# A change to a kernel

A Trainium2 kernel in raw Bass. Each change is traced through the code before it is run; then its result is given, and at the end why.

## The inputs

From the reference program:

~~~python
kernel_name = 'mk_recurrent_d2_jaxref_r8_4d73da'
~~~

The reference program's inputs, by name, type and shape:

~~~text
L0_attn_x: float32 [1, 1024, 256]
L0_attn_w_qkv: float32 [256, 768]
L0_attn_w_out: float32 [256, 256]
L0_attn_ln_scale: float32 [16]
L0_attn_ln_bias: float32 [16]
L0_ffn_gate_W_packed: int32 [2048, 128]
L0_ffn_gate_scales: float32 [2048, 8]
L0_ffn_up_W_packed: int32 [2048, 128]
L0_ffn_up_scales: float32 [2048, 8]
L0_ffn_down_W_packed: int32 [256, 1024]
L0_ffn_down_scales: float32 [256, 64]
L1_attn_Wq: float32 [256, 2048]
L1_attn_Wk: float32 [256, 512]
L1_attn_Wv: float32 [256, 512]
L1_attn_Wo: float32 [2048, 256]
L1_attn_bo: float32 [256]
L1_ffn_router_w: float32 [32, 256]
L1_ffn_expert_bias: float32 [32]
L1_ffn_gate_w: float32 [32, 128, 256]
L1_ffn_up_w: float32 [32, 128, 256]
L1_ffn_down_w: float32 [32, 256, 128]
L1_ffn_shared_gate_w: float32 [128, 256]
L1_ffn_shared_up_w: float32 [128, 256]
L1_ffn_shared_down_w: float32 [256, 128]
~~~

## The kernel

This version passes the check below. Parts that the changes do not touch are left out, as marked.

~~~python
from contextlib import ExitStack
import numpy as np
import concourse.bass as bass
from concourse import mybir
ALU = mybir.AluOpType
ACT = mybir.ActivationFunctionType
F32 = mybir.dt.float32
F32R = mybir.dt.float32r
F16 = mybir.dt.float16
I32 = mybir.dt.int32
U32 = mybir.dt.uint32
AX_X = mybir.AxisListType.X
P = 128
TOK = 1024
# ... lines 15 to 17 left out
HALF = 512
# ... lines 19 to 48 left out
NBLK = NE + NOVER
# ... lines 50 to 65 left out
def build_program(nc, x_in, wqkv_in, wout_in, lns_in, lnb_in, packed_in, scales_in,
# ... lines 67 to 70 left out
    with ExitStack() as ctx:
        def sem(name):
            return ctx.enter_context(nc.semaphore(name))
# ... lines 74 to 182 left out
        sin1 = sb("sin1", [P, TOK])
        swap = sb("swap", [P, 2, HALF])
# ... lines 185 to 209 left out
        before = sb("before", [P, P])
# ... lines 211 to 227 left out
            return xn_tok[:, b % NT, :]
        ps = ctx.enter_context(nc.psum_tensor("ps", [P, 8, HALF], F32))
        psf = ps[:, :, :].rearrange("p b n -> p (b n)")
        in_x, in_const, in_wqkv, in_l0c = [sem("in_x0"), sem("in_x1")], sem("in_const"), sem("in_wqkv"), sem("in_l0c")
        in_wout, in_pk, in_l1c = sem("in_wout"), [sem("in_pk0"), sem("in_pk1")], sem("in_l1c")
        in_wqk, in_wo, in_wv = [sem("in_wqk0"), sem("in_wqk1")], [sem("in_wo0"), sem("in_wo1")], sem("in_wv")
        in_router = sem("in_router")
        in_ew = [sem(f"in_ew{g}") for g in range(len(EGROUPS))]
        in_xg = [sem(f"in_xg{i}") for i in range(NT)]
        in_aux = sem("in_aux")
        in_y4 = [sem(f"in_y4{i}") for i in range(YLOADS)]
        y_sent = [sem(f"y_sent{i}") for i in range(YRING)]
        blank_ready, blank_sent = sem("blank_ready"), sem("blank_sent")
        mask_ready, rk_ready, rk_ps, rk_read = sem("mask_ready"), sem("rk_ready"), sem("rk_ps"), sem("rk_read")
        slots_ready, x_sent = sem("slots_ready"), sem("x_sent")
        xg_ps, xg_copied, hT_ps, hT_copied = sem("xg_ps"), sem("xg_copied"), sem("hT_ps"), sem("hT_copied")
        y_copied, ws_hi_ready, ws_ready = sem("y_copied"), sem("ws_hi_ready"), sem("ws_ready")
        pair_ready, fin_ps = sem("pair_ready"), sem("fin_ps")
        vec = sem("vec")
        pool_step = sem("pool_step")
        act_step = sem("act_step")
        consts_ready = sem("consts_ready")
        var_ready, sd_ready, xn_ready = sem("var_ready"), sem("sd_ready"), sem("xn_ready")
        xT_ps, xT_hi_ready, xT_ready = sem("xT_ps"), sem("xT_hi_ready"), sem("xT_ready")
        wqkv_hi_ready, wqkv_ready = sem("wqkv_hi_ready"), sem("wqkv_ready")
        qkv_ps = sem("qkv_ps")
        hvar_ready, hsd_ready = sem("hvar_ready"), sem("hsd_ready")
        qk_ready, stk_hi, stk_ready, stk_ps = sem("qk_ready"), sem("stk_hi"), sem("stk_ready"), sem("stk_ps")
        s0_ps, s0_sq, s0_four, s0_mask = sem("s0_ps"), sem("s0_sq"), sem("s0_four"), sem("s0_mask")
        o0_used, o0_copied, o0_turned, o0_ready = sem("o0_used"), sem("o0_copied"), sem("o0_turned"), sem("o0_ready")
        wout_hi_ready, wout_ready = sem("wout_hi_ready"), sem("wout_ready")
        oT_ps, oT_hi_ready, oT_ready = sem("oT_ps"), sem("oT_hi_ready"), sem("oT_ready")
        so_ps = sem("so_ps")
        qk_split, qk_centred, qk_squared, qk_scaled = (sem("qk_split"), sem("qk_centred"), sem("qk_squared"),
                                                      sem("qk_scaled"))
        qk_var = sem("qk_var")
        nib_ready, dq_ready, w0_ready, w0_hi_ready, w0_lo_ready = (
            sem("nib_ready"), sem("dq_ready"), sem("w0_ready"), sem("w0_hi_ready"), sem("w0_lo_ready"))
        g0_ready = sem("g0_ready")
        stk_k_ready, xn_act_ready = sem("stk_k_ready"), sem("xn_act_ready")
        stk_read_act, stk_read_dve = sem("stk_read_act"), sem("stk_read_dve")
        qk_copied, v0_copied = sem("qk_copied"), sem("v0_copied")
        gu0_ps, gelu_ready, h0_ready, dn0_ps = sem("gu0_ps"), sem("gelu_ready"), sem("h0_ready"), sem("dn0_ps")
        fT_ready, f_ps, fth_ready, x_ready = sem("fT_ready"), sem("f_ps"), sem("fth_ready"), sem("x_ready")
        table_ready = sem("table_ready")
# ... lines 273 to 279 stand in the diff
        cT_ps, cT_read = sem("cT_ps"), sem("cT_read")
        wo_hi_ready, wo_ready = sem("wo_hi_ready"), sem("wo_ready")
        s_ps, s_added = sem("s_ps"), sem("s_added")
        lgT_ps, lgT_copied = sem("lgT_ps"), sem("lgT_copied")
        rw_hi_ready, rw_ready, lg_ps, lg_read = sem("rw_hi_ready"), sem("rw_ready"), sem("lg_ps"), sem("lg_read")
        sp_a, sp_b = sem("sp_a"), sem("sp_b")
        gu1_ps, clip_ready, silu_ready, h1_ready, dn1_ps = (
            sem("gu1_ps"), sem("clip_ready"), sem("silu_ready"), sem("h1_ready"), sem("dn1_ps"))
        out_sent = sem("out_sent")
        block = ctx.enter_context(nc.Block())
        @block.sync
        def _(sp):
            def to_all(v, n):
                return v.rearrange("(a n) -> a n", a=1).to_broadcast((P, n))
            for i in range(2):
                sp.dma_start(x_tok[:, 4 * i:4 * i + 4, :], x_in[i * HALF:(i + 1) * HALF, :].rearrange("(t p) d -> p t d", p=P))\
                    .then_inc(in_x[i], 16)
            sp.dma_start(ident[:], ident_in).then_inc(in_const, 16)
            sp.dma_start(wqkv[:], wqkv_in.rearrange("(p c) n -> p c n", c=NC)).then_inc(in_wqkv, 16)
            for J in range(NJ):
                if J >= 2:
                    sp.wait_ge(w0_ready, J - 1)
                b = J % 2
                sp.dma_start(pk[:, b], packed_in[J]).then_inc(in_pk[b], 16)
                sp.dma_start(pks[:, b], scales_in[J]).then_inc(in_pk[b], 16)
                if J == 1:
                    sp.dma_start(rope0[:], rope0_in).then_inc(in_l0c, 16)
                    sp.dma_start(lns[:, 0, :], to_all(lns_in, D0)).then_inc(in_l0c, 16)
                    sp.dma_start(lns[:, 1, :], to_all(lnb_in, D0)).then_inc(in_l0c, 16)
                    sp.dma_start(wout[:], wout_in.rearrange("(c p) n -> p c n", p=P)).then_inc(in_wout, 16)
            sp.wait_ge(blank_ready, 1)
            sp.dma_start(xg_dram.rearrange("(b p) d -> p b d", p=P),
                         blank[:].rearrange("p (a d) -> p a d", a=1).to_broadcast((P, NBLK, ROW))).then_inc(blank_sent, 16)
            sp.wait_ge(x_ready, NT)
            for n in range(2):
                sp.dma_start(wqk[:, n], wqk_in[n]).then_inc(in_wqk[n], 16)
            sp.dma_start(rw[:], rw_in).then_inc(in_router, 16)
            sp.dma_start(ebias[:], to_all(eb_in, NE)).then_inc(in_router, 16)
            sp.dma_start(iota[:], iota_in).then_inc(in_router, 16)
            sp.dma_start(wv, wv_in.rearrange("(p c) n -> p c n", c=NC)).then_inc(in_wv, 16)
            sp.dma_start(cos1[:], cos1_in).then_inc(in_l1c, 16)
            sp.dma_start(sin1[:], sin1_in).then_inc(in_l1c, 16)
            sp.dma_start(dist[:], dist_in).then_inc(in_l1c, 16)
            sp.dma_start(bo[:], to_all(bo_in, D)).then_inc(in_l1c, 16)
            def load_experts(g):
                u = slice(*EGROUPS[g])
# ... lines 326 to 340 left out
            sp.wait_ge(pj_rot, 2 * len(PROJ))
# ... lines 342 to 368 left out
        def _(pe):
# ... lines 370 to 381 left out
            def qkv0():
                pe.wait_ge(wqkv_ready, 1)
                for t in range(NT):
# ... lines 385 to 389 left out
                    tk = slice(t * P, (t + 1) * P)
                    for o, cols in ((ps[:, b, :], slice(0, 2 * D)), (ps[:, b + 1, 0:D], slice(2 * D, 3 * D))):
                        for c in range(NC):
                            last = mm3(o, xT_hi[:, c, tk], xT_lo[:, c, tk], wqkv_hi[:, c, cols], wqkv_lo[:, c, cols],
# ... lines 394 to 417 left out
            def scores0(n):
# ... lines 419 to 423 left out
                for h, j, a, e, at in score_spans(n):
                    rows = slice(64 * (h % 2), 64 * (h % 2) + STK)
# ... lines 426 to 450 left out
            def project_out0():
# ... lines 452 to 460 left out
                for t in range(NT):
                    if t >= 2:
                        pe.wait_ge(x_ready, t - 1)
                    tk = slice(t * P, (t + 1) * P)
                    for c in range(NC):
                        last = mm3(ps[:, 4 + t % 2, 0:D], oT_hi[:, c, tk], oT_lo[:, c, tk], wout_hi[:, c], wout_lo[:, c],
                                   c == 0, c == NC - 1)
                    last.then_inc(so_ps, 1)
            def gate_up(s, w_hi, w_lo, done):
                half = s % 2
                tk = slice(half * HALF, (half + 1) * HALF)
                for m in range(2):
                    for c in range(NC):
                        last = mm3(ps[:, 2 * (s % 2) + m, :], w_hi(m, c), w_lo(m, c), xT_hi[:, c, tk],
                                   xT_lo[:, c, tk], c == 0, c == NC - 1)
# ... lines 476 to 519 left out
            def values1(t):
# ... lines 521 to 524 left out
                tk = slice(t * P, (t + 1) * P)
                for c in range(NC):
                    last = mm3(ps[:, 4 + t % 2, :], xT_hi[:, c, tk], xT_lo[:, c, tk], wv_hi[:, c], wv_lo[:, c],
                               c == 0, c == NC - 1)
                last.then_inc(v_ps, 1)
            def side_slot():
                n = side[0]
                side[0] += 1
                if n >= 2:
                    name, a, b = SIDE[n - 2]
                    if name == "project":
                        pe.wait_ge(pj_cos, 2 * a + b + 1)
# ... lines 537 to 548 left out
            def project(n, half):
# ... lines 550 to 553 left out
                tk = slice(half * HALF, (half + 1) * HALF)
                for c in range(NC):
                    last = mm3(o, wqk_hi[:, n % 2, c], wqk_lo[:, n % 2, c], xT_hi[:, c, tk], xT_lo[:, c, tk],
                               c == 0, c == NC - 1)
                last.then_inc(pj_ps, 1)
            def scores1(h, j):
                n = h * NT + j
                if j == 0:
                    pe.wait_ge(parts_ready, part_of["project", PROJ.index(("q", h)), 1] + 1)
# ... lines 563 to 566 left out
                kk = slice(j * P, (j + 1) * P)
                for a, e in spans((NT - j) * P):
                    qq = slice(j * P + a, j * P + e)
# ... lines 570 to 592 left out
            def project_out1(m, t):
# ... lines 594 to 597 left out
                tk = slice(t * P, (t + 1) * P)
                for i in range(PAIR):
                    last = mm3(o[:, 0:D], cT_hi[:, i, tk], cT_lo[:, i, tk], wo_hi[:, i], wo_lo[:, i], i == 0, i == PAIR - 1)
                last.then_inc(s_ps, 1)
            def logits(_, half):
                pe.wait_ge(rw_ready, 1)
                o = side_slot()
                tk = slice(half * HALF, (half + 1) * HALF)
                for c in range(NC):
                    last = mm3(o[0:NE, :], rw_hi[:, c], rw_lo[:, c], xT_hi[:, c, tk], xT_lo[:, c, tk], c == 0, c == NC - 1)
# ... lines 608 to 639 left out
            def gate_up1(b):
# ... lines 641 to 657 left out
                else:
                    pe.wait_ge(ws_ready, 1)
                    tk = slice((b - NBLK) * P, (b - NBLK + 1) * P)
                    for c in range(NC):
                        cc = slice(c * P, (c + 1) * P)
                        last = mm3(o, xT_hi[:, c, tk], xT_lo[:, c, tk], ws_hi[:, :, cc], ws_lo[:, :, cc], c == 0, c == NC - 1)
# ... lines 664 to 679 left out
            def moe(s):
# ... lines 681 to 699 left out
            for step in STEPS1:
                {"project": project, "scores": scores1, "context": context, "turn": turn_context, "values": values1,
                 "moe": moe, "out": project_out1, "logits": logits, "turn_logits": turn_logits, "ranks": ranks}[step[0]](*step[1:])
            for s in range(MOE_EARLY, NSTEP + 2):
                moe(s)
# ... lines 705 to 707 left out
        def _(act):
# ... lines 709 to 716 left out
            def layernorm_hi(layer):
                for k in range(2 * NHALF):
                    half, c = k // NC, k % NC
                    act.wait_ge(xT_ps, 4 * layer + k + 1)
                    act.activation(xT_hi[:, c, half * HALF:(half + 1) * HALF], ps[:, k, :], ACT.Copy)\
                        .then_inc(xT_hi_ready, 1)
            def collect_f(n_dn, dn_done, fT):
                act.wait_ge(dn_done, n_dn)
                for c in range(NC):
                    act.activation(fT[:, c, 0:HALF], ps[:, 4 + 2 * c, :], ACT.Copy).then_inc(fT_ready, 1)
            def high0(J):
# ... lines 728 to 730 left out
                act.activation(w0_hi[:, J % 3], w0[:], ACT.Copy).then_inc(w0_hi_ready, 1)
# ... lines 732 to 735 left out
            act.activation(wqkv_hi[:], wqkv[:], ACT.Copy).then_inc(wqkv_hi_ready, 1)
# ... lines 737 to 739 left out
            for t in range(NT):
                act.wait_ge(qkv_ps, t + 1)
                act.activation(qk_tok[:, t, :], ps[:, 4 + 2 * (t % 2), :], ACT.Copy).then_inc(qk_copied, 1)
# ... lines 743 to 761 left out
            for t in range(NT + 1):
                if t < NT:
# ... lines 764 to 766 left out
                    for m, places in ((0, slice(0, 4, 2)), (1, slice(0, 2))):
                        src = qk_tok[:, t, m * D:(m + 1) * D].rearrange("p (h a d) -> p h a d", h=H0, a=1)
                        act.activation(stack[:, t % 2, m, :, places, :].bitcast(F32R),
                                       src.to_broadcast((P, H0, 2, D0)), ACT.Copy).then_inc(stk_hi, 1)
                if t >= 1:
                    r = t - 1
                    for q in (0, 2):
                        act.wait_ge(stk_ps, 4 * r + q + 1)
                        act.activation((QT, KT)[q // 2][:, 0:4, r * P:(r + 1) * P],
                                       ps[:, q, :].rearrange("p (i n) -> p i n", i=4), ACT.Copy).then_inc(stk_read_act, 1)
                    act.wait_ge(f_ps, t)
                    act.activation(g0_tok[:, r, :], ps[:, 6 + r % 2, 0:D], ACT.Silu, scale=FP16_ONE).then_inc(g0_ready, 1)
            def copy_out0(g):
                act.wait_ge(o0_used, NT * (g + 1))
                if g >= 1:
                    act.wait_ge(o0_turned, g)
                act.activation(o_raw[:], psf[:, 2048 + 1024 * (g % 2):3072 + 1024 * (g % 2)], ACT.Copy)\
                    .then_inc(o0_copied, 1)
            act.wait_ge(stk_ready, NT)
            act.wait_ge(stk_k_ready, NT)
            for n in range(len(UNITS0)):
                R, heads, a, e = UNITS0[n]
                w = e - a
                act.wait_ge(s0_ps, n + 1)
                if R >= RING:
                    act.wait_ge(o0_used, R - RING + 1)
                at = 1024 * (n % 2)
                dst = A0_unit(n)
                if len(heads) == 2:
                    src = psf[:, at:at + 1024].rearrange("p (h n) -> p h n", h=2)[:, :, 0:w]
                else:
                    src = psf[:, at:at + 1024].rearrange("p (b k n) -> p k b n", b=2, k=2)[:, :, :, 0:w]
                    dst = dst.rearrange("p (k b) n -> p k b n", k=2)
                act.activation(dst, src, ACT.Square).then_inc(s0_sq, 1)
                if R >= NT and R % NT == 3 and heads[0] == 0 and a == 0:
                    copy_out0(R // NT - 1)
                if n == 3:
                    act.wait_ge(in_wout, 16)
                    act.activation(wout_hi[:], wout[:], ACT.Copy).then_inc(wout_hi_ready, 1)
            copy_out0(H0 // QUAD - 1)
            for k in range(2 * NHALF):
                half, c = k // NC, k % NC
                act.wait_ge(oT_ps, k + 1)
                act.activation(oT_hi[:, c, half * HALF:(half + 1) * HALF], ps[:, k, :], ACT.Copy).then_inc(oT_hi_ready, 1)
            layernorm_sd(1)
            layernorm_norm(1)
            act.wait_ge(in_router, 48)
            act.activation(rw_hi[:], rw[:], ACT.Copy).then_inc(rw_hi_ready, 1)
            act.wait_ge(in_wv, 16)
            act.activation(wv_hi, wv, ACT.Copy).then_inc(wv_hi_ready, 1)
            def split_wqk(n):
                act.wait_ge(in_wqk[n % 2], 16 * (n // 2 + 1))
                if n >= 2:
                    act.wait_ge(pj_ps, 2 * (n - 1))
                act.activation(wqk_hi[:, n % 2], wqk[:, n % 2], ACT.Copy).then_inc(wqk_hi_ready, 1)
            split_wqk(0)
            split_wqk(1)
            layernorm_hi(1)
            def split_wo(m):
                act.wait_ge(in_wo[m % 2], 16 * (m // 2 + 1))
# ... lines 827 to 832 stand in the diff
                if kind == "q" and hd >= 2:
                    act.wait_ge(s1_ps, NT * (hd - 1))
                if kind == "k" and hd >= 2:
                    act.wait_ge(s1_ps, NT * REP * (hd - 1))
                dst = (q_hi if kind == "q" else k_hi)[:, hd % 2, half * HALF:(half + 1) * HALF]
                act.activation(dst, rot[:, part_of["project", n, half] % 3], ACT.Copy).then_inc(parts_hi, 1)
            def scores(h, j):
                n = h * NT + j
                w = (NT - j) * P
                act.wait_ge(s1_bias, n + 1)
                act.activation(cap[:, n % 2, 0:w], cap[:, n % 2, 0:w], ACT.Tanh, scale=1.0 / (CAP * float(D1) ** 0.5))\
                    .then_inc(act_step, 1)
                act.wait_ge(act_step, n + 1)
                if j == 0 and h >= 2:
                    act.wait_ge(c_ps, 3 * (h - 1))
                act.activation(P1[:, h % 2, OFF[j]:OFF[j] + w], cap[:, n % 2, 0:w], ACT.Exp, scale=CAP)\
                    .then_inc(s1_exp, 1)
            def turn_part(h, half):
                act.wait_ge(cT_read, 2 * h + half + 1)
                if h >= PAIR:
                    act.wait_ge(s_ps, NT * (h // PAIR))
                act.activation(cT_hi[:, h % PAIR, half * HALF:(half + 1) * HALF],
                               rot[:, part_of["turn", h, half] % 3], ACT.Copy).then_inc(parts_hi, 1)
            def router(part):
                if part == 0:
                    act.wait_ge(lg_read, 1)
                    act.activation(r_b[:], r_a[:], ACT.Exp, scale=-1.0).then_inc(sp_a, 1)
                elif part == 1:
                    act.wait_ge(sp_b, 1)
                    act.activation(r_d[:], r_c[:], ACT.Ln).then_inc(sp_a, 1)
                elif part == 2:
                    act.wait_ge(sp_b, 2)
                    act.activation(r_b[:], r_a[:], ACT.Sqrt).then_inc(sp_a, 1)
            def copy_rows(b):
                act.wait_ge(xg_ps, b + 1)
                if b >= 3:
                    act.wait_ge(gu1_ps, b - 2)
                act.activation(xT1[:, b % 3].rearrange("p c n -> p (c n)"), ps[:, b % 2, 0:D], ACT.Copy).then_inc(xg_copied, 1)
            def silu1(b):
                act.wait_ge(clip_ready, b + 1)
                if b >= 2:
                    act.wait_ge(h1_ready, b - 1)
                act.activation(sg[:, b % 2, :], gu[:, b % 2, 0:P], ACT.Silu).then_inc(silu_ready, 1)
            def copy_y(b):
                act.wait_ge(dn1_ps, b + 1)
                if b == 0:
                    act.wait_ge(in_aux, 16)
                if b >= YRING:
                    act.wait_ge(y_sent[b % YRING], 16 * (b // YRING))
                act.activation(y_sb[:, b % YRING, :], ps[:, 6 + b % 2, 0:D], ACT.Identity,
                               scale=aux_s[:, b, 1:2]).then_inc(y_copied, 1)
            def moe(s):
                if s < NBLK:
                    copy_rows(s)
                if s >= 1:
                    silu1(s - 1)
                if 0 <= s - 3 < NBLK:
                    copy_y(s - 3)
                if s == NE + 4:
# ... lines 892 to 899 stand in the diff
                act.wait_ge(fin_ps, t + 1)
                if t >= 4:
                    act.wait_ge(x_ready, NT + t - 3)
                act.activation(mix1_a[:, t % 4, :], ps[:, 6 + t % 2, 0:D], ACT.Silu).then_inc(fth_ready, 1)
        @block.vector
        def _(dve):
            steps = [2]
            def link(ins):
                steps[0] += 1
                ins.then_inc(vec, 1)
                dve.wait_ge(vec, steps[0])
            def rsqrt(sd, var, r, t):
                link(dve.reciprocal(r, sd))
                link(dve.tensor_tensor(t, r, r, ALU.mult))
                link(dve.tensor_tensor(t, t, var, ALU.mult))
                link(dve.tensor_scalar(t, t, -0.5, 1.5, ALU.mult, ALU.add))
                link(dve.tensor_tensor(r, r, t, ALU.mult))
            def layernorm_stats(layer):
                if layer == 0:
                    for t in range(NT):
                        if t % 4 == 0:
                            dve.wait_ge(in_x[t // 4], 16)
                        link(dve.bn_stats(ln_stats[:, t % 2, :], x_tok[:, t, :]))
                        link(dve.bn_aggr(ln_mv[:, t, :], ln_stats[:, t % 2, :]))
                dve.tensor_scalar(ln_var[:], ln_mv[:, :, 1], LN_EPS, None, ALU.add).then_inc(var_ready, 1)
            def tile_stats(t):
                dve.wait_ge(x_ready, t + 1)
                link(dve.bn_stats(ln_stats[:, t % 2, :], x_tok[:, t, :]))
                link(dve.bn_aggr(ln_mv[:, t, :], ln_stats[:, t % 2, :]))
            def layernorm_norm(layer):
                dve.wait_ge(sd_ready, layer + 1)
                rsqrt(ln_sd[:], ln_var[:], ln_r[:], ln_t[:])
                dve.scalar_tensor_tensor(out=ln_t[:], in0=ln_mv[:, :, 0], scalar=-1.0, in1=ln_r[:], op0=ALU.mult,
                                         op1=ALU.mult).then_inc(shift_ready, 1)
                for t in range(NT // 2):
                    dve.tensor_scalar(xn_tok[:, t, :], x_tok[:, t, :], ln_mv[:, t, 0:1], ln_r[:, t:t + 1],
                                      ALU.subtract, ALU.mult).then_inc(xn_ready, 1)
            def layernorm_lo(layer):
                for k in range(2 * NHALF):
                    half, c = k // NC, k % NC
                    dve.wait_ge(xT_hi_ready, 4 * layer + k + 1)
                    tk = slice(half * HALF, (half + 1) * HALF)
                    dve.tensor_tensor(xT_lo[:, c, tk], ps[:, k, :], xT_hi[:, c, tk].bitcast(F32), ALU.subtract)\
                        .then_inc(xT_ready, 1)
            dve.memset(o_raw[:], 0.0)
            dve.memset(blank[:], 0.0).then_inc(vec, 1)
# ... lines 946 to 982 left out
            def centre_tile(t):
# ... lines 984 to 988 left out
                link(dve.tensor_scalar(hm[:, 1, :], hm[:, 0, :], 1.0 / D0, None, ALU.mult))
# ... lines 990 to 995 left out
            def norm_tile(t):
                qd = qk_tok[:, t, :].rearrange("p (h d) -> p h d", **hd)
                rs = hr[:, t, :].rearrange("p (h a) -> p h a", a=1).to_broadcast((P, 2 * H0, D0))
                link(dve.tensor_tensor(qd, qd, rs, ALU.mult))
                dve.tensor_tensor(qd, qd, lns[:, 0:1, :].to_broadcast((P, 2 * H0, D0)), ALU.mult).then_inc(qk_scaled, 1)
            dve.wait_ge(in_l0c, 48)
            for s in range(2 * U0):
# ... lines 1003 to 1005 left out
                dve.scalar_tensor_tensor(out=h0[:, s % 3, :], in0=e0_g[:, s % 3, :], scalar=FP16_ONE,
                                         in1=ps[:, 2 * (s % 2) + 1, :], op0=ALU.mult, op1=ALU.mult).then_inc(h0_ready, 1)
# ... lines 1008 to 1016 left out
                if s == VAR_STEP:
                    dve.wait_ge(qk_var, NT)
                    dve.tensor_scalar(hv[:], hv[:], 1.0 / D0, LN_EPS, ALU.mult, ALU.add).then_inc(hvar_ready, 1)
# ... lines 1020 to 1038 left out
            def read_out0(g):
# ... lines 1040 to 1046 left out
                dve.tensor_tensor(dst, o[:, :, :, 0:D0], o_rden[:].to_broadcast((P, NT, QUAD, D0)), ALU.mult)\
# ... lines 1048 to 1050 left out
            for n in range(len(UNITS0)):
# ... lines 1052 to 1054 left out
                dve.tensor_tensor(a, a, a, ALU.mult).then_inc(s0_four, 1)
                if R >= NT and R % NT == 5 and heads[0] == 0:
                    read_out0(R // NT - 1)
                if n == 3:
                    dve.wait_ge(wout_hi_ready, 1)
                    dve.tensor_tensor(wout_lo[:], wout[:], wout_hi[:].bitcast(F32), ALU.subtract).then_inc(wout_ready, 1)
            read_out0(H0 // QUAD - 1)
            for k in range(2 * NHALF):
                half, c = k // NC, k % NC
                tk = slice(half * HALF, (half + 1) * HALF)
                dve.wait_ge(oT_hi_ready, k + 1)
                dve.tensor_tensor(oT_lo[:, c, tk], ps[:, k, :], oT_hi[:, c, tk].bitcast(F32), ALU.subtract)\
                    .then_inc(oT_ready, 1)
            for t in range(NT):
                dve.wait_ge(so_ps, t + 1)
                if t >= 2:
                    dve.wait_ge(x_ready, t - 1)
                if t == 0:
                    dve.wait_ge(g0_ready, NT)
                dve.tensor_tensor(mix0_b[:, t % 2, :], ps[:, 4 + t % 2, 0:D], g0_tok[:, t, :], ALU.mult).then_inc(mixed, 1)
                if t >= 1:
                    tile_stats(t - 1)
            tile_stats(NT - 1)
            layernorm_stats(1)
            layernorm_norm(1)
            dve.memset(V1[:, :, :, D1:D1 + 1], 1.0)
            layernorm_lo(1)
            def logits(_, half):
                dve.wait_ge(lgT_ps, half + 1)
                dve.tensor_copy(lgT[:, half * HALF:(half + 1) * HALF], ps[0:NE, 6 + side_of["logits", 0, half] % 2, :])\
                    .then_inc(lgT_copied, 1)
            def turn_logits(*_):
                dve.wait_ge(lg_ps, 1)
                o = ps[:, 6 + side_of["turn_logits", 0, 0] % 2, 0:NT * NE]
                link(dve.tensor_copy(lg[:], o.rearrange("p (t e) -> p t e", t=NT)))
                link(dve.tensor_scalar(r_a[:], lg[:], -1.0, None, ALU.mult))
                dve.tensor_tensor(r_a[:], r_a[:], lg[:], ALU.max).then_inc(lg_read, 1)
            def values(t):
                dve.wait_ge(v_ps, t + 1)
                dve.tensor_copy(V1[:, t, :, 0:D1], ps[:, 4 + t % 2, :].rearrange("p (g d) -> p g d", g=G1))\
                    .then_inc(v_read, 1)
            dve.wait_ge(in_l1c, 64)
            dve.memset(ones[:], 1.0).then_inc(mask_ready, 1)
            dve.tensor_scalar(before[:], dist[:, 0:P], 0.0, None, ALU.is_lt).then_inc(mask_ready, 1)
            def project(n, half):
# ... lines 1100 to 1115 stand in the diff
                dve.wait_ge(s1_ps, n + 1)
                if n >= 2:
                    dve.wait_ge(s1_exp, n - 1)
                slope = float(np.float32(2.0) ** np.float32(-(h + 1) * 8.0 / H1))
                dve.scalar_tensor_tensor(out=cap[:, n % 2, 0:w], in0=dist[:, 0:w], scalar=slope,
                                         in1=psf[:, 1024 * (n % 2):1024 * (n % 2) + w], op0=ALU.mult, op1=ALU.add)\
                    .then_inc(s1_bias, 1)
            def context(h, r):
                k = 3 * h + r
                tiles = min(3, NT - 3 * r)
                dve.wait_ge(c_ps, k + 1)
                if k >= 1:
                    dve.wait_ge(c_ready, k)
                if h >= 2 and r == 0:
                    dve.wait_ge(cT_ps, 2 * (h - 1))
                o = ps[:, 4 + k % 2, 0:tiles * (D1 + 1)].rearrange("p (t d) -> p t d", t=tiles)
                link(dve.reciprocal(c_rden[:, 0:tiles], o[:, :, D1:D1 + 1]))
                dve.tensor_tensor(ctx_tok[:, h % 2, 3 * r:3 * r + tiles, :], o[:, :, 0:D1],
                                  c_rden[:, 0:tiles].to_broadcast((P, tiles, D1)), ALU.mult).then_inc(c_ready, 1)
            def turn(h, half):
                k = part_of["turn", h, half]
                dve.wait_ge(cT_ps, 2 * h + half + 1)
                if k >= 3:
                    dve.wait_ge(parts_ready, k - 2)
                dve.tensor_copy(rot[:, k % 3], ps[:, 6 + side_of["turn", h, half] % 2, :]).then_inc(cT_read, 1)
            def add_out(m, t):
                dve.wait_ge(s_ps, NT * m + t + 1)
                if m >= 1 and t == 0:
                    dve.wait_ge(s_added, NT * m)
                dve.tensor_tensor(s_tok[:, t, :], ps[:, 6 + side_of["out", m, t] % 2, 0:D],
                                  bo[:] if m == 0 else s_tok[:, t, :], ALU.add).then_inc(s_added, 1)
            def router(part):
                if part == 0:
                    dve.wait_ge(sp_a, 1)
                    dve.tensor_scalar(r_c[:], r_b[:], 1.0, None, ALU.add).then_inc(sp_b, 1)
                    dve.wait_ge(sp_b, 1)
                    link(dve.tensor_scalar(r_a[:], r_c[:], 1.0, None, ALU.is_equal))
                elif part == 1:
                    dve.wait_ge(sp_a, 2)
                    link(dve.tensor_scalar(r_c[:], r_c[:], -1.0, None, ALU.add))
                    link(dve.tensor_tensor(r_c[:], r_c[:], r_a[:], ALU.add))
                    link(dve.tensor_tensor(r_d[:], r_d[:], r_a[:], ALU.add))
                    link(dve.reciprocal(r_a[:], r_c[:]))
                    link(dve.tensor_tensor(r_d[:], r_d[:], r_b[:], ALU.mult))
                elif part == 2:
                    link(dve.tensor_tensor(r_d[:], r_d[:], r_a[:], ALU.mult))
                    link(dve.tensor_scalar(r_c[:], lg[:], 0.0, None, ALU.max))
                    dve.tensor_tensor(r_a[:], r_d[:], r_c[:], ALU.add).then_inc(sp_b, 1)
                elif part == 3:
# ... lines 1165 to 1168 left out
                    link(dve.tensor_tensor(r_d[:], r_d[:], r_a[:], ALU.mult))
                    link(dve.tensor_tensor(r_d[:], r_d[:], r_b[:], ALU.add))
                    link(dve.tensor_scalar(r_b[:], r_d[:], 0.5, None, ALU.mult))
# ... lines 1172 to 1190 left out
                elif part == 13:
                    dve.wait_ge(rk_ready, 1)
                    link(dve.tensor_tensor(r_d[:], r_m[:], r_b[:], ALU.mult))
# ... lines 1194 to 1196 left out
                    link(dve.tensor_tensor(r_d[:], r_d[:], r_inv[:].to_broadcast((P, NT, NE)), ALU.mult))
# ... lines 1198 to 1204 left out
                elif part == 15:
                    link(dve.tensor_tensor(r_t[:, 4, :], r_t[:, 2, :], r_t[:, 1, :], ALU.subtract))
                    link(dve.tensor_tensor(r_t[:, 4, :], r_t[:, 4, :], iota[:], ALU.subtract))
                    link(dve.tensor_scalar(r_t[:, 5, :], r_t[:, 4, :], float(P), float((NE - 1) * P), ALU.mult, ALU.add))
                    link(dve.tensor_scalar(r_t[:, 6, :], iota[:], float(P), None, ALU.mult))
                elif part == 16:
                    link(dve.scalar_tensor_tensor(out=r_c[:], in0=r_k[:], scalar=float(P), in1=each_tile(r_t[:, 5, :]),
                                                  op0=ALU.is_ge, op1=ALU.mult))
                    link(dve.tensor_tensor(r_s[:], r_k[:], r_c[:], ALU.add))
                elif part == 17:
# ... lines 1215 to 1217 left out
                    link(dve.tensor_scalar(e_off[:], over_of, float(NE - 1), float(3 * D), ALU.min, ALU.mult))
                elif part < 18 + 2 * TOPK:
                    k = (part - 18) // 2
                    if part % 2 == 0:
# ... lines 1222 to 1224 left out
                        link(dve.tensor_tensor(picked, pick_of, one, ALU.mult))
                    else:
                        link(dve.tensor_reduce(place_of[:, k], picked, AX_X, ALU.add))
                else:
# ... lines 1229 to 1232 left out
                    link(dve.tensor_scalar(xa[:, :, D].bitcast(U32), iota[:, k * NT:(k + 1) * NT], float(P), dist[:, 0:1],
                                           ALU.mult, ALU.add))
# ... lines 1235 to 1237 left out
            def ranks(*_):
                dve.wait_ge(rk_ps, 1)
                o = ps[:, 6 + side_of["ranks", 0, 0] % 2, :]
# ... lines 1241 to 1250 left out
            def inner(b):
# ... lines 1252 to 1254 left out
                dve.tensor_tensor(h1[:, b % 2, :], sg[:, b % 2, :], gu[:, b % 2, P:2 * P], ALU.mult).then_inc(h1_ready, 1)
# ... lines 1256 to 1261 left out
            def moe(s):
# ... lines 1263 to 1271 left out
            for step in DVE_STEPS1:
                {"project": project, "scores": scores, "turn": turn, "context": context, "out": add_out,
                 "values": values, "logits": logits, "turn_logits": turn_logits, "router": router,
                 "ranks": ranks, "moe": moe}[step[0]](*step[1:])
            for s in range(MOE_EARLY, NSTEP + 2):
                moe(s)
# ... lines 1278 to 1282 left out
            for t in range(NT + 1):
                if t < NT:
                    add_pairs(t)
                if t >= 1:
                    r = t - 1
                    dve.wait_ge(fth_ready, r + 1)
                    link(dve.tensor_tensor(mix1_b[:, r % 4, :], mix1_a[:, r % 4, :], s_tok[:, r, :], ALU.mult))
                    dve.tensor_tensor(x_tok[:, r, :], x_tok[:, r, :], mix1_b[:, r % 4, :], ALU.add).then_inc(x_ready, 1)
        @block.gpsimd
        def _(pool):
# ... lines 1293 to 1302 left out
            def scale0(J):
# ... lines 1304 to 1308 left out
                for m in range(3):
                    sc = pks[:, J % 2, m:m + 1, :].to_broadcast((P, 2, 2 * P))
                    dst = w0[:, m] if m < 2 else w0_dn[:, J % 3]
                    last = pool.tensor_tensor(dst, dq_half[:, m], sc, ALU.mult)
# ... lines 1313 to 1317 left out
            def rotate_tile(t):
# ... lines 1319 to 1325 left out
                pool.tensor_tensor(ra, qd, rope0[:, t, 0:1, :].to_broadcast((P, 2 * H0, D0)), ALU.mult)
                pool.tensor_tensor(rb[:, :, 0:hf], qd[:, :, hf:], rope0[:, t, 1:2, 0:hf].to_broadcast((P, 2 * H0, hf)),
                                   ALU.mult)
                pool.tensor_tensor(rb[:, :, hf:], qd[:, :, 0:hf], rope0[:, t, 1:2, hf:].to_broadcast((P, 2 * H0, hf)),
                                   ALU.mult).then_inc(qk_split, 1)
# ... lines 1331 to 1367 left out
            def scores(h, j):
                causal(P1[:, h % 2, OFF[j]:OFF[j] + P], s1_exp, h * NT + j, s1_mask)
            def split_wqk(n):
# ... lines 1371 to 1373 left out
            def split_wo(m):
                pool.wait_ge(wo_hi_ready, m + 1)
                pool.tensor_tensor(wo_lo[:], wo[:, m % 2], wo_hi[:].bitcast(F32), ALU.subtract).then_inc(wo_ready, 1)
            def project(n, half):
                i = 2 * n + half
                r = rot[:, part_of["project", n, half] % 3]
                pool.wait_ge(pj_cos, i + 1)
                pool.tensor_tensor(r, r, swap[:, i % 2, :], ALU.add).then_inc(pj_rot, 1)
            def low_part(step, hi, lo):
                pool.wait_ge(parts_hi, part_of[step] + 1)
                pool.tensor_tensor(lo, rot[:, part_of[step] % 3], hi.bitcast(F32), ALU.subtract).then_inc(parts_ready, 1)
            def project_part(n, half):
                kind, hd = PROJ[n]
                hi, lo = ((q_hi, q_lo) if kind == "q" else (k_hi, k_lo))
                tk = slice(half * HALF, (half + 1) * HALF)
                low_part(("project", n, half), hi[:, hd % 2, tk], lo[:, hd % 2, tk])
            def turn_part(h, half):
                tk = slice(half * HALF, (half + 1) * HALF)
                low_part(("turn", h, half), cT_hi[:, h % PAIR, tk], cT_lo[:, h % PAIR, tk])
# ... lines 1393 to 1407 left out
            split_wqk(0)
            split_wqk(1)
            for step in POOL_STEPS1:
                {"project": project, "project_part": project_part, "scores": scores, "turn_part": turn_part,
                 "split_wqk": split_wqk, "split_wo": split_wo, "send": send}[step[0]](*step[1:])
# ... lines 1413 to 1421 left out
def schedule():
    steps = []
    first = PROJ.index(("q", 0))
    for i, n in enumerate(range(first + 1)):
        steps += [("project", n, 0)] + [("values", 2 * i)] * i + [("values", 2 * i + 1)] * i
        steps += [("project", n, 1)] + [("values", 0), ("values", 1)] * (i == 0)
    steps += [("values", t) for t in range(4, NT)]
    for h in range(H1 + 1):
        todo = []
        if h + 1 < H1:
            at = PROJ.index(("q", h + 1))
            if h % REP == 2 and h // REP + 1 < G1:
                todo += [("project", at - 1, 1)]
            todo += [("project", at, 0), ("project", at, 1)]
            if h % REP == 1 and h // REP + 1 < G1:
                todo += [("project", at + 1, 0)]
        if h == 0:
            todo += [("logits", 0, 0), ("logits", 0, 1), ("turn_logits", 0, 0)]
        for j in range(NT):
            if h < H1:
                steps.append(("scores", h, j))
            if h >= 1:
                steps.append(("context", h - 1, j))
            outs = [("out", (h - 2) // PAIR - 1, 1 + 2 * j + i) for i in (0, 1) if 1 + 2 * j + i < NT]
            outs = outs if h >= PAIR + 2 and (h - 2) % PAIR == 0 else []
            steps += outs[:1]
            if todo:
                steps.append(todo.pop(0))
            steps += outs[1:]
            if h >= 2 and j in (3, 4):
                steps.append(("turn", h - 2, j - 3))
            if h >= PAIR + 1 and (h - 2) % PAIR == PAIR - 1 and j == 7:
                steps += [("out", (h - 2) // PAIR, 0)]
            if h == RANKS_AT and j == 3:
                steps.append(("ranks", 0, 0))
    steps += [("turn", H1 - 1, 0), ("turn", H1 - 1, 1)]
    steps += [("moe", s) for s in range(MOE_EARLY)]
    steps += [("out", H1 // PAIR - 1, t) for t in range(NT)]
    return steps
STEPS1 = schedule()
SIDE = [s for s in STEPS1 if s[0] in ("project", "turn", "out", "logits", "turn_logits", "ranks")]
side_of = {s: n for n, s in enumerate(SIDE)}
part_of = {s: n for n, s in enumerate([s for s in STEPS1 if s[0] in ("project", "turn")])}
def follow(engine):
    out, later = [], []
    for n, s in enumerate(STEPS1):
        name = s[0]
        if name == "scores" and s[2] == 0:
            out += later
            later = []
        if name == "scores":
            out.append(s)
            if engine in ROUTER and NT * s[1] + s[2] in ROUTER[engine]:
                out.append(("router", ROUTER[engine].index(NT * s[1] + s[2])))
            if engine == "pool" and NT * s[1] + s[2] in SEND_AT:
                out.append(("send", SEND_AT.index(NT * s[1] + s[2])))
        elif name == "context":
# ... lines 1479 to 1485 stand in the diff
                if name == "project" and s[2] == 1 and s[1] + 2 < len(PROJ):
                    later.append(("split_wqk", s[1] + 2))
                if s == ("turn", 0, 0):
                    later.append(("split_wo", 0))
        elif name == "moe":
            if engine != "pool":
                out.append(s)
        elif name in ("out", "logits", "turn_logits", "ranks", "values"):
            if engine == "dve":
                out.append(s)
            elif name == "out" and s[2] == NT - 1 and s[1] + 1 < H1 // PAIR:
                later.append(("split_wo", s[1] + 1))
        if name == "scores" or not any(x[0] == "scores" for x in STEPS1[:n]) or \
                not any(x[0] == "scores" for x in STEPS1[n:]):
            out += later
            later = []
    return out
ACT_STEPS1 = follow("act")
DVE_STEPS1 = follow("dve")
POOL_STEPS1 = follow("pool")
def kernel(**inputs):
    import numpy as _np
    import concourse.bacc as _bacc
    from concourse import mybir as _mybir
    from concourse.bass_utils import run_bass_kernel_spmd as _run
    a = {k: _np.asarray(v) for k, v in inputs.items()}
    inv0 = (_np.float32(1.0) / _np.power(_np.float32(10000.0), _np.arange(0, D0, 2, dtype=_np.float32) / _np.float32(D0))).astype(_np.float32)
    ang0 = _np.arange(TOK, dtype=_np.float32)[:, None] * inv0[None, :]
    c0, s0 = _np.cos(ang0), _np.sin(ang0)
    rope0 = _np.stack([_np.concatenate([c0, c0], 1), _np.concatenate([-s0, s0], 1)], 1).astype(_np.float32)
    rope0 = rope0.reshape(NT, P, 2, D0).transpose(1, 0, 2, 3)
    inv1 = (_np.float32(1.0) / _np.power(_np.float32(10000.0), _np.arange(0, D1, 2, dtype=_np.float32) / _np.float32(D1))).astype(_np.float32)
    ang1 = (_np.arange(TOK, dtype=_np.float32)[:, None] * inv1[None, :]).T
    c1, s1 = _np.cos(ang1), _np.sin(ang1)
    consts = {
# ... lines 1521 to 1527 stand in the diff
    def blocks(w):
        return w.T.reshape(w.shape[1], NJ, P, 2).transpose(1, 0, 3, 2).reshape(NJ, w.shape[1], 2 * P)
    def rows(v):
        return _np.repeat(v, P // v.shape[1], axis=1)
    def heads(w, n):
        return w.reshape(P, NC, n, D1 // 2, 2).transpose(2, 0, 1, 4, 3).reshape(n, P, NC * D1)
    def chunks(w):
        return w.transpose(0, 2, 1).reshape(len(w), P, D)
    def with_shared(name):
        return _np.concatenate([a[f"L1_ffn_{name}_w"], a[f"L1_ffn_shared_{name}_w"][None]], 0)
    wq, wk = heads(a["L1_attn_Wq"], H1), heads(a["L1_attn_Wk"], G1)
    feeds = {
        "x": a["L0_attn_x"].reshape(TOK, D), "wqkv": a["L0_attn_w_qkv"], "wout": a["L0_attn_w_out"],
        "lns": a["L0_attn_ln_scale"], "lnb": a["L0_attn_ln_bias"],
        "packed": _np.stack([blocks(a["L0_ffn_gate_W_packed"]), blocks(a["L0_ffn_up_W_packed"]),
                             a["L0_ffn_down_W_packed"].T.reshape(NJ, P, D)], 2),
        "scales": _np.stack([rows(blocks(a["L0_ffn_gate_scales"])), rows(blocks(a["L0_ffn_up_scales"])),
                             rows(a["L0_ffn_down_scales"].T.reshape(NJ, D // BLK, D))], 2),
        "wqk": _np.stack([(wq if kind == "q" else wk)[i] for kind, i in PROJ]), "wv": a["L1_attn_Wv"],
        "wo": a["L1_attn_Wo"], "bo": a["L1_attn_bo"],
        "rw": a["L1_ffn_router_w"].T.reshape(P, NC, NE), "eb": a["L1_ffn_expert_bias"],
        "experts": _np.stack([chunks(with_shared("gate")), chunks(with_shared("up")),
                              with_shared("down").transpose(0, 2, 1)], 2),
        **consts,
    }
    nc = _bacc.Bacc("TRN2", target_bir_lowering=False, num_devices=1)
    arrays, args = {}, []
    for name, v in feeds.items():
        v = _np.ascontiguousarray(v)
        arrays[f"in_{name}"] = v
        args.append(nc.dram_tensor(f"in_{name}", v.shape, _mybir.dt.from_np(v.dtype), kind="ExternalInput").ap())
    out = nc.dram_tensor("out", (1, TOK, D), F32, kind="ExternalOutput").ap()
    build_program(nc, *args, out)
    r = _run(nc, [arrays], core_ids=[0])
    return r.results[0]["out"]
~~~

## The check

Each version is built for the chip and then run in the instruction-level simulator with its race detector on. The run must end, and the outputs must be finite and agree with the reference within bounds. A version can fail by a data race, a semaphore race, a deadlock, NaN or inf, wrong values, a read of memory that it has not written, or a refusal by the build. The simulator fills memory that was never written with NaN and refuses most reads of bytes that still belong to an earlier tile. The race detector takes semaphore waits and drains, with what follows from them, as order. Queue order serves between TensorE's matmuls and transposes, except in the row-tile case below; on another engine it does not order a compute instruction's write after an earlier compute instruction's read, whatever the distance. It also counts as data races, when nothing orders them, two engines on one PSUM bank and 32-partition quadrant, reads included; two matmuls from different row tiles of one tiling mode into one bank and quadrant; and two Pool instructions in which different Q7 cores both read or both write the same 16 partitions, the cores being counted from each operand's start partition. A wait on an engine's compute instruction covers its earlier compute instructions. Most reads of SBUF or PSUM bytes last written under another tensor's name are refused, padding included.

## Change 1, to the kernel above

~~~diff
--- before.py
+++ after.py
@@ -273,7 +273,7 @@
         mixed, shift_ready = sem("mixed"), sem("shift_ready")
         wv_hi_ready, wv_ready, v_ps, v_read = sem("wv_hi_ready"), sem("wv_ready"), sem("v_ps"), sem("v_read")
         wqk_hi_ready, wqk_ready = sem("wqk_hi_ready"), sem("wqk_ready")
-        pj_ps, pj_cos, pj_rot = sem("pj_ps"), sem("pj_cos"), sem("pj_rot")
+        pj_ps, pj_turned, pj_cos, pj_rot = sem("pj_ps"), sem("pj_turned"), sem("pj_cos"), sem("pj_rot")
         parts_hi, parts_ready = sem("parts_hi"), sem("parts_ready")
         s1_ps, s1_bias, s1_exp, s1_mask = sem("s1_ps"), sem("s1_bias"), sem("s1_exp"), sem("s1_mask")
         c_ps, c_ready = sem("c_ps"), sem("c_ready")
@@ -827,6 +827,15 @@
                 if m >= 1:
                     act.wait_ge(s_ps, NT * m)
                 act.activation(wo_hi[:], wo[:, m % 2], ACT.Copy).then_inc(wo_hi_ready, 1)
+            def swap_halves(n, half):
+                i = 2 * n + half
+                act.wait_ge(pj_ps, i + 1)
+                if i >= 2:
+                    act.wait_ge(pj_rot, i - 1)
+                b = ps[:, 6 + side_of["project", n, half] % 2, :]
+                for to, frm in ((slice(0, 64), slice(64, 128)), (slice(64, 128), slice(0, 64))):
+                    last = act.activation(swap[to, i % 2, :], b[frm, :], ACT.Copy)
+                last.then_inc(pj_turned, 1)
             def project_part(n, half):
                 act.wait_ge(pj_rot, 2 * n + half + 1)
                 kind, hd = PROJ[n]
@@ -892,8 +901,8 @@
                     act.wait_ge(in_ew[-1], 16)
                     act.activation(ws_hi[:], expert(NE)[:, 0:2, :], ACT.Copy).then_inc(ws_hi_ready, 1)
             for step in ACT_STEPS1:
-                {"project_part": project_part, "scores": scores, "turn_part": turn_part, "split_wqk": split_wqk,
-                 "split_wo": split_wo, "router": router, "moe": moe}[step[0]](*step[1:])
+                {"project": swap_halves, "project_part": project_part, "scores": scores, "turn_part": turn_part,
+                 "split_wqk": split_wqk, "split_wo": split_wo, "router": router, "moe": moe}[step[0]](*step[1:])
             for s in range(MOE_EARLY, NSTEP + 1):
                 moe(s)
             for t in range(NT):
@@ -1100,16 +1109,12 @@
                 i = 2 * n + half
                 tk = slice(half * HALF, (half + 1) * HALF)
                 b = ps[:, 6 + side_of["project", n, half] % 2, :]
-                dve.wait_ge(pj_ps, i + 1)
+                dve.wait_ge(pj_turned, i + 1)
                 k = part_of["project", n, half]
                 if k >= 3:
                     dve.wait_ge(parts_ready, k - 2)
-                if i >= 2:
-                    dve.wait_ge(pj_rot, i - 1)
                 dve.tensor_tensor(rot[:, k % 3], b, cos1[:, tk], ALU.mult)
-                for to, frm in ((slice(0, 64), slice(64, 128)), (slice(64, 128), slice(0, 64))):
-                    last = dve.tensor_tensor(swap[to, i % 2, :], b[frm, :], sin1[frm, tk], ALU.mult)
-                last.then_inc(pj_cos, 1)
+                dve.tensor_tensor(swap[:, i % 2, :], swap[:, i % 2, :], sin1[:, tk], ALU.mult).then_inc(pj_cos, 1)
             def scores(h, j):
                 n = h * NT + j
                 w = (NT - j) * P
@@ -1479,7 +1484,7 @@
             if engine == "dve" and (s[2] % 3 == 2 or s[2] == NT - 1):
                 out.append(("context", s[1], s[2] // 3))
         elif name in ("project", "turn"):
-            if engine == "dve" or (engine == "pool" and name == "project"):
+            if engine == "dve" or name == "project":
                 out.append(s)
             if engine != "dve":
                 later.append((name + "_part", *s[1:]))
@@ -1521,7 +1526,7 @@
         "ident": _np.eye(P, dtype=_np.float32),
         "rope0": rope0,
         "cos1": _np.concatenate([c1, c1], 0),
-        "sin1": _np.concatenate([s1, -s1], 0),
+        "sin1": _np.concatenate([-s1, s1], 0),
         "dist": (_np.arange(P)[:, None] - _np.arange(TOK)[None, :]).astype(_np.float32),
         "iota": _np.tile(_np.arange(NE, dtype=_np.float32), (P, 1)),
     }
~~~

### Trace

1. The diff, hunk by hunk.
- Hunk 1: adds the semaphore `pj_turned`.
- Hunk 2: adds `swap_halves` on ScalarE. It waits on `pj_ps` and `pj_rot`, makes two Copy activations from PSUM bank `6 + side_of % 2` into `swap[:, i % 2, :]` with the 64-partition halves exchanged, and increments `pj_turned`.
- Hunk 3: maps `"project"` to `swap_halves` in the ScalarE table.
- Hunk 4: VectorE `project` waits on `pj_turned` instead of `pj_ps` and drops its `pj_rot` wait. One in-place multiply of `swap` by `sin1` replaces two multiplies from PSUM.
- Hunk 5: `follow` gives `project` steps to all three engines.
- Hunk 6: `sin1` becomes `[-s1, s1]`.

2. Values. Before, `swap[to] = b[frm] * sin1[frm]` with `sin1 = [s1, -s1]`. So `swap[0:64] = b[64:128] * (-s1)` and `swap[64:128] = b[0:64] * s1`. After, the copy gives `swap[0:64] = b[64:128]`, multiplied by `sin1[0:64] = -s1`, and `swap[64:128] = b[0:64]`, multiplied by `sin1[64:128] = s1`. The products are identical, and a Copy from fp32 to fp32 adds no rounding of dtype. The sign flip in hunk 6 matches the move.

3. Operands. ScalarE reads `b[frm, :]`, 64 partitions by 512 fp32 in one bank, and writes 64 partitions of SBUF that start at 64 or 0. ScalarE may read PSUM and write SBUF. An output start that differs from the input start is new for ScalarE here, and the Trainium skill does not say that it is refused. Both starts are multiples of 32. The new VectorE instruction has two SBUF inputs, `swap[:, i % 2, :]` and `sin1[:, tk]`, both from partition 0. The Trainium skill, "VectorE: DVE Perf Modes", names the hang and the refusal only for SBUF inputs that start apart. `pj_turned` is one more semaphore of the 256 on the core, of which some are reserved, and the printed list holds under 200.

4. PSUM bank 6 or 7: ScalarE against TensorE and VectorE. Does ScalarE read before the matmuls finish? `act.wait_ge(pj_ps, i + 1)` follows `last.then_inc(pj_ps, 1)`, so it does not. Do ScalarE and VectorE read the bank together? The Trainium skill, "PSUM — Partial Sum Buffer", counts two readers on one bank and quadrant as a collision. VectorE reads `b` only after `dve.wait_ge(pj_turned, i + 1)`, and that increment sits on the second copy and covers the first. TensorE reuses the bank two side slots later, after `pe.wait_ge(pj_cos, 2 * a + b + 1)`. `pj_cos` sits on the `swap` multiply, which follows the `rot` multiply that reads `b` and the `pj_turned` wait. Both readers are therefore done. From side slot 2 on, the previous user of the same bank is ordered through `side_slot`, then `pj_ps`. While ScalarE reads side slot n, the other reader, VectorE, can be at slot n-1 only, which is the other bank.

5. Slot `swap[:, i % 2]`. The counts `i + 1` need the projects in ascending `i`, which the unchanged `pj_ps` counts already require. For i = 0 and 1 there is no wait on `pj_rot`, and these are the first writes. For i = 2, slot 0, ScalarE waits on `pj_rot >= 1`, which is the Pool add of i = 0. That add reads `swap[:, 0]` after `pj_cos >= 1`, so VectorE's in-place write of i = 0 is covered too. For i = 7, slot 1, the wait is `pj_rot >= 6`, the add of i = 5. The last trip, `i = 2 * len(PROJ) - 1`, waits on `pj_rot >= i - 1`, the add of i - 2. The wait dropped from VectorE is inherited through `pj_turned >= i + 1`, since ScalarE passed the `pj_rot` wait before copying. ScalarE writes all 128 partitions under the name `swap` before VectorE reads them. The two copies write disjoint partitions.

6. First write of `swap` against earlier tenants of its bytes. The `sb` helper is left out, so any aliasing cannot be traced. The first copy follows `pj_ps >= 1` and ScalarE's `layernorm_hi(1)`. The old first write also followed VectorE's `layernorm_lo(1)`. The project matmuls read `xT_lo`, and their guard is in lines 550 to 553, which are left out.

7. Other VectorE duties of the dropped waits. `pj_ps` is implied by `pj_turned`. `rot[:, k % 3]` keeps `dve.wait_ge(parts_ready, k - 2)`, and the Pool `low_part` behind that increment follows the Pool add on the same slot. `sin1` and `cos1` keep `dve.wait_ge(in_l1c, 64)`.

8. Deadlock in the opening, where `later` is flushed after every step. ScalarE runs `swap_halves(0,0)`, `project_part(0,0)`, `swap_halves(0,1)`, `project_part(0,1)`, `split_wqk(2)`. The chain for i = 0 is `pj_ps` 1, `pj_turned` 1, `pj_cos` 1, `pj_rot` 1, `parts_hi` 1, `parts_ready` 1. Each link waits on an earlier step. For k = 3, VectorE needs `parts_ready >= 2`, given by parts flushed two steps before. `split_wqk(2)` waits on `pj_ps >= 2`, which `swap_halves(0,1)` has already passed.

9. Deadlock in the steady part. `follow` places `project` at its position in `STEPS1` on ScalarE, after `scores(h, j)` and the flushed parts of earlier steps. Its own part comes after `scores(h, j+1)`. A cycle needs an instruction waiting on one later in this order. TensorE `project(n, half)` needs `wqk` split for n, queued in `later` at `("project", n-2, 1)`. With h % REP == 1 the todo is q(at,0), q(at,1), k(at+1,0) at j = 0, 1, 2. The split for at+1 was queued at `("project", at-1, 1)`, the previous q head, and was flushed a whole head earlier. With h % REP == 2 the todo is (at-1,1), (at,0), (at,1). The split for `at` was queued at (at-2,1), also in the previous head. The split for at+1, queued at j = 0, flushes after j = 1 and waits on `pj_ps >= 2 * at`, which project (at-1,1) gives. In the opening every split is flushed at once. No project copy stands ahead of the split it needs.

10. The remaining waits of `swap_halves`. `pj_rot >= i - 1` needs Pool `project` i-2, which needs VectorE `project` i-2 with `parts_ready >= k - 2`. That part lies three part steps back. Projects and turns occur at most two per scores interval, so it was flushed before. TensorE's `side_slot` waits on VectorE steps earlier in `STEPS1`. VectorE `scores(h, j+1)` now stands behind `pj_turned`, which stands behind ScalarE `scores(h, j)`. That step needs `s1_bias` from VectorE's earlier `scores(h, j)` and `c_ps >= 3 * (h - 1)` from head h-2. ScalarE router part 0 waits on `lg_read` from VectorE's `turn_logits`, and parts 1 and 2 wait on VectorE steps placed by `ROUTER`, whose values are left out. Every printed edge points backwards.

11. `pj_turned` has one incrementing engine, once per project, in ascending order. `act_step` counts are untouched by the added copies.

12. Weighing. No fault is found in the printed lines. The riskiest new access is ScalarE's read of bank 6 or 7 beside VectorE's read of it, closed by `dve.wait_ge(pj_turned, i + 1)`. The overwrite of `swap` is closed by `act.wait_ge(pj_rot, i - 1)`. What remains open lies in left-out lines: router placement and aliasing. The version is expected to pass.

Verdict before the run: it passes the check (chance of passing: 82 in 100).

### Result

The version passed the check.

## Why change 1 passed

A near version failed with a data race:

~~~text
PsumBankConflict: PSUM bank conflict (core 0): Activation READ(ps) and the earlier DVE READ(ps) both use PSUM bank 6, partitions 64-95, and nothing orders them: the earlier instruction is DVE instruction #333 and engine Activation is only synchronized with DVE instructions through #328.
Prior Instruction I-9068 : DVE TensorTensor wait:S[pj_ps]>=1 out=[dt.float32@rot_set:[[1536, 128], [1, 512]]] in=[dt.float32@ps_set+3072:[[4096, 128], [1, 512]], dt.float32@cos1_set:[[1024, 128], [1, 512]]] op=AluOpType.mult 
[cut]
~~~

From that version to this one:

~~~diff
--- before.py
+++ after.py
@@ -1110,10 +1110,9 @@
                 tk = slice(half * HALF, (half + 1) * HALF)
                 b = ps[:, 6 + side_of["project", n, half] % 2, :]
-                dve.wait_ge(pj_ps, i + 1)
+                dve.wait_ge(pj_turned, i + 1)
                 k = part_of["project", n, half]
                 if k >= 3:
                     dve.wait_ge(parts_ready, k - 2)
                 dve.tensor_tensor(rot[:, k % 3], b, cos1[:, tk], ALU.mult)
-                dve.wait_ge(pj_turned, i + 1)
                 dve.tensor_tensor(swap[:, i % 2, :], swap[:, i % 2, :], sin1[:, tk], ALU.mult).then_inc(pj_cos, 1)
             def scores(h, j):
~~~

The change adds a second reader of the projection's PSUM bank: ScalarE now runs `act.activation(swap[to, i % 2, :], b[frm, :], ACT.Copy)` while VectorE still reads `b` in `dve.tensor_tensor(rot[:, k % 3], b, cos1[:, tk], ALU.mult)`. The deciding rule is in the check's text and in the Trainium skill, "PSUM — Partial Sum Buffer": two engines on one bank and 32-partition quadrant collide, reads against reads included. The line that keeps it right is `dve.wait_ge(pj_turned, i + 1)` at the head of VectorE's `project`; `pj_turned` is incremented on the second copy, which covers the first.

The near version kept `dve.wait_ge(pj_ps, i + 1)` there and waited on `pj_turned` only before the `swap` multiply. Both engines were then released by the same `pj_ps` count. The message shows this: I-9068, `wait:S[pj_ps]>=1`, writes `rot` from `ps_set+3072` (6 × 512, bank 6) and `cos1`, so i = 0. The ScalarE read on partitions 64-95 is likely the first copy, `b[64:128]`; its text is cut.

The other risks close too: `act.wait_ge(pj_rot, i - 1)` guards the overwrite of `swap`, `pe.wait_ge(pj_cos, 2 * a + b + 1)` guards bank reuse, and `sin1 = [-s1, s1]` keeps the products. Behaviour on a chip: not run.

The trace in hindsight. Step 4 decided it: it named the read-against-read collision and closed it with `dve.wait_ge(pj_turned, i + 1)`, the line the near version lacked at that place. Step 8 holds a false count: for k = 3, `dve.wait_ge(parts_ready, k - 2)` waits on `parts_ready >= 1`, not 2, which is the part of k = 0, three part steps back as step 10 says; the wait still points backwards, so the conclusion stands. Step 6 rested on the left-out `sb` helper and the guard of the project matmuls; step 4's claim about other side slots on the left-out branches of `side_slot`; steps 9 and 10 on the unprinted `PROJ`, `REP` and `ROUTER`. The pass settles, for the build and simulator, aliasing of `swap`, router placement, deadlock freedom, the semaphore count, and the ScalarE copy whose output starts at another partition than its input.

To carry over. When a change moves part of a PSUM evacuation to a second engine while the first still reads the same bank, check that one reader waits on the other's completion before its first access to that bank, not only before it uses the other's output; a shared wait on the matmul's semaphore releases both readers together.
